# A change to a kernel

A Trainium2 kernel in Tile for eight cores. Each change is traced through the code before it is run; then its result is given, and at the end why.

## The inputs

From the reference program:

~~~python
kernel_name = 'mk_adaln_ffn_d2_seqx_r4_fa6ca3'
~~~

The reference program's inputs, by name, type and shape, before any split over the cores:

~~~text
x: bfloat16 [4, 512, 512]
cond_2048: bfloat16 [4, 512]
L0_cond_W_ih: bfloat16 [512, 1536]
L0_cond_W_hh: bfloat16 [512, 1536]
L0_cond_b_ih: bfloat16 [1536]
L0_cond_b_hh: bfloat16 [1536]
L0_ffn_weight: bfloat16 [512, 512]
L0_ffn_lora_A: bfloat16 [8, 16, 512]
L0_ffn_lora_B: bfloat16 [8, 512, 16]
L0_ffn_router_w: bfloat16 [8, 512]
L1_ffn_gate_w: bfloat16 [8, 512]
L1_ffn_gate_b: bfloat16 [8]
L1_ffn_w1: bfloat16 [8, 1024, 512]
L1_ffn_b1: bfloat16 [8, 1024]
L1_ffn_w2: bfloat16 [8, 512, 512]
L1_ffn_b2: bfloat16 [8, 512]
~~~

## The kernel

This version passes the check below. Parts that the changes do not touch are left out, as marked.

~~~python
import numpy as np
from concourse import mybir
import concourse.bass as bass
from concourse.libnrt import PhysicalAddress, get_dma_mask_from_physical
from concourse.masks import make_identity
from concourse.replica_groups import logical_to_physical_core_id
F32 = mybir.dt.float32
BF = mybir.dt.bfloat16
HF = mybir.dt.float16
U32 = mybir.dt.uint32
A = mybir.ActivationFunctionType
O = mybir.AluOpType
P = 128
WARM = 24
NT = 256
N = WARM + NT
NH = N // 2
FULL = (0, 1, 0, 1, 0, 1)
SWEEPS = len(FULL) + 1
TOL = 2.0**-6
ALL = [list(range(8))]
def input_shard_spec():
    e = ("core_a", "core_b", "hbm")
    return {
        "L1_ffn_w1": (e, None, None),
        "L1_ffn_w2": (e, None, None),
    }
def kernel(tc, ins, outs):
# ... lines 29 to 36 left out
    with tc.tile_pool(name="sb", bufs=1) as sb:
        wp_cm = tc.tile_pool(name="wp", bufs=1)
        wp = wp_cm.__enter__()
        ea_cm = tc.tile_pool(name="ea", bufs=1)
        ea = ea_cm.__enter__()
        e0_cm = tc.tile_pool(name="e0", bufs=2)
        wk = e0 = e0_cm.__enter__()
        xm = sb.tile([P, 2, 512], BF, name="xm")
        xw = sb.tile([WARM, 512], BF, name="xw")
        wih = e0.tile([P, 4, 3, 4, P], BF, name="wih", bufs=1)
        whh = ea.tile([P, 4, 3, 4, P], BF, name="whh")
        def load_w(eng, dst, src, d2, gs=range(3)):
            v = src.rearrange("(k p) (g m) -> p k g m", p=P, g=3)
            d = dst[:, :, :, d2 * 2 : d2 * 2 + 2, :].rearrange("p k g a m -> p k g (a m)")
            for g in gs:
                eng.dma_start(out=d[:, :, g], in_=v[:, :, g, d2 * 256 : (d2 + 1) * 256])
# ... lines 53 to 56 left out
        bb = ea.tile([P, 1536], BF, name="bb")
        br = ea.tile([P, 3, N], BF, name="br")
# ... lines 59 to 62 left out
        crow = ea.tile([P, 512], BF, name="crow")
# ... lines 64 to 77 left out
        w1l = ea.tile([P, 4, 2, 512], BF, name="w1l")
        w2l = ea.tile([P, 4, 512], BF, name="w2l")
# ... lines 80 to 84 left out
        w0l = ea.tile([P, 4, 512], BF, name="w0l")
        nc.sync.dma_start(out=w0l[:], in_=ins["L0_ffn_weight"].rearrange("(o p) d -> p o d", p=P))
        al = ea.tile([P, 512], BF, name="al")
        nc.sync.dma_start(out=al[:], in_=ins["L0_ffn_lora_A"].rearrange("e r d -> (e r) d"))
        rg = ea.tile([16, 512], BF, name="rg")
        nc.sync.dma_start(out=rg[0:8, :], in_=ins["L0_ffn_router_w"])
        nc.sync.dma_start(out=rg[8:16, :], in_=ins["L1_ffn_gate_w"])
        gb = sb.tile([1, 8], BF, name="gb")
        nc.sync.dma_start(out=gb[:], in_=ins["L1_ffn_gate_b"][None, :])
        b1l = ea.tile([32, 256], BF, name="b1l")
        nc.sync.dma_start(out=b1l[:], in_=ins["L1_ffn_b1"].rearrange("e (i q) -> (e i) q", i=4))
        b2l = sb.tile([8, 512], BF, name="b2l")
        nc.sync.dma_start(out=b2l[:], in_=ins["L1_ffn_b2"])
        bl = ea.tile([P, 4, 8, 16], BF, name="bl")
# ... lines 99 to 102 left out
        iof = ea.tile([P, 512], HF, name="iof")
        nc.gpsimd.iota(iof[:], pattern=[[1, 512]], base=1, channel_multiplier=0, allow_small_or_imprecise_dtypes=True)
        identb = sb.tile([P, P], BF, name="identb")
        make_identity(nc, identb[:])
        identh = sb.tile([P, P], HF, name="identh")
        ones = sb.tile([1, P], BF, name="ones")
        nc.gpsimd.memset(ones[:], 1.0)
        iop = sb.tile([P, 2, 4], F32, name="iop")
# ... lines 111 to 114 left out
        io8 = sb.tile([P, 2, 8], U32, name="io8")
        nc.gpsimd.iota(io8[:], pattern=[[0, 2], [1, 8]], base=0, channel_multiplier=0)
        ioc = sb.tile([P, P], HF, name="ioc")
        nc.gpsimd.iota(ioc[:], pattern=[[1, P]], base=1, channel_multiplier=0, allow_small_or_imprecise_dtypes=True)
        onesm = sb.tile([P, P], HF, name="onesm")
        nc.gpsimd.memset(onesm[:], 1.0)
        tri = sb.tile([P, P], HF, name="tri")
# ... lines 122 to 125 left out
        ixc = ea.tile([P, 2, 4], F32, name="ixc")
        SG = sb.tile([P, 4, 8], HF, name="SG")
        xT = sb.tile([P, 4, N], BF, name="xT")
        gi = ea.tile([P, 12, N], HF, name="gi")
        bias = sb.tile([P, 16], F32, name="bias")
        brz = sb.tile([P, 12], F32, name="brz")
        Hb = [sb.tile([P, 4, N + 8], HF, name=f"H{i}") for i in range(2)]
        wsh = wp.tile([P, 6144], BF, name="wsh")
        wall = sb.tile([P, 8, 6144], BF, name="wall")
        w0T = sb.tile([P, 4, 512], BF, name="w0T")
        arT = sb.tile([P, 4, 136], BF, name="arT")
        gT = sb.tile([P, 4, 8], BF, name="gT")
        bT = sb.tile([P, 512], BF, name="bT")
        S = sb.tile([P, 4, 512], HF, name="S")
        b1g = sb.tile([P, 32], F32, name="b1g")
        b1n = sb.tile([P, 32], F32, name="b1n")
        with tc.tile_pool(name="pp", bufs=2, space=bass.MemoryType.PSUM) as pp:
            ps_cm = tc.tile_pool(name="ps", bufs=3, space=bass.MemoryType.PSUM)
            ps = ps_cm.__enter__()
            CUT = ((0, WARM + P), (WARM + P, N))
            def pst(shape, dt, name):
                return ps.tile(shape, dt, name=name, tag="ps")
            def interp(pool, crow, S, ks, ix=None):
                if ix is None:
                    ix = interp_pos(pool, crow)
                for k in ks:
                    hat(pool, ix, S, k)
                return ix
            def interp_pos(pool, crow):
                ix = pool.tile([P, 512], F32, name="ix", bufs=1)
                nc.vector.tensor_scalar(out=ix[:], in0=crow[:], scalar1=1.0, scalar2=255.5, op0=O.add, op1=O.mult)
                nc.vector.tensor_scalar(out=ix[:], in0=ix[:], scalar1=0.0, scalar2=511.0, op0=O.max, op1=O.min)
                return ix
            def hat(pool, ix, S, k):
                ta = pool.tile([P, 512], HF, name=f"ta{k // 2}", bufs=1)
                tb = pool.tile([P, 512], HF, name=f"tb{k // 2}", bufs=1)
                eng = nc.vector if k < 2 else nc.gpsimd
                eng.tensor_scalar(out=ta[:], in0=ix[:], scalar1=iop[:, 0, k : k + 1], scalar2=0.0, op0=O.add, op1=O.max)
                eng.tensor_scalar(out=tb[:], in0=ix[:], scalar1=-1.0, scalar2=iop[:, 1, k : k + 1], op0=O.mult, op1=O.add)
                if k < 2:
                    nc.vector.scalar_tensor_tensor(out=S[:, k, :], in0=tb[:], scalar=0.0, in1=ta[:], op0=O.max, op1=O.min)
                else:
                    nc.gpsimd.tensor_scalar(out=ta[:], in0=ta[:], scalar1=1.0, scalar2=None, op0=O.min)
                    nc.gpsimd.tensor_scalar(out=tb[:], in0=tb[:], scalar1=0.0, scalar2=1.0, op0=O.max, op1=O.min)
                    nc.gpsimd.tensor_tensor(out=S[:, k, :], in0=ta[:], in1=tb[:], op=O.mult)
# ... lines 171 to 175 left out
            t = pp.tile([P, 512], F32, name="dum", tag="pp")
# ... lines 177 to 180 left out
            t = pp.tile([P, 4, P], BF, name="tx", tag="pp")
# ... lines 182 to 192 left out
            t = pp.tile([P, 8], F32, name="tb", tag="pp")
# ... lines 194 to 201 left out
            bhn = ea.tile([P, 4, WARM + P], HF, name="bhn")
# ... lines 203 to 207 left out
            R = ea.tile([P, 4, N], HF, name="R")
            Hn = Hb[0]
            for d2 in range(2):
# ... lines 211 to 213 left out
                for gate in range(3):
                    if d2 == 1 and gate == 2:
                        t = [pp.tile([P, 512], F32, name=f"tn{dd}", tag="pp") for dd in range(2)]
# ... lines 217 to 231 left out
                z = wk.tile([P, 2, N], HF, name="z0")
                zc = wk.tile([P, 2, N], HF, name="zc0")
# ... lines 234 to 237 left out
                else:
                    nc.scalar.copy(gis(0), gp[0][2][:, :, :N])
                tm = wk.tile([P, 2, N], HF, name="tm0")
                for dd in range(2):
                    dt = d2 * 2 + dd
                    nc.vector.scalar_tensor_tensor(
                        out=tm[:, dd], in0=R[:, dt], scalar=bias[:, 8 + dt : 9 + dt], in1=gp[2][dd][:, :N], op0=O.mult, op1=O.add
                    )
                if d2 == 1:
                    nc.vector.tensor_copy(out=gis(1), in_=gp[1][2][:, :, :N])
                nc.scalar.activation(tm[:], tm[:], A.Tanh)
                if d2 == 0:
                    nc.scalar.copy(gis(2), gp[2][2][:, :, :N])
                else:
                    for dd in range(2):
                        nc.scalar.copy(gis(2)[:, dd], gp[2][dd][:, :N])
                nc.vector.tensor_tensor(out=zc[:], in0=zc[:], in1=tm[:], op=O.mult)
                for lo, hi in CUT:
                    for dd in range(2):
                        dt = d2 * 2 + dd
                        nc.vector.tensor_tensor_scan(
                            out=Hn[:, dt, lo + 1 : hi + 1], data0=z[:, dd, lo:hi], data1=zc[:, dd, lo:hi],
                            initial=Hn[:, dt, lo : lo + 1], op0=O.mult, op1=O.add,
                        )
            interp(ea, crow, S, (1,), ix)
            wshv = wsh[:, 0:4096].rearrange("p (k t i) -> p k t i", k=4, t=2)
            w2v = wsh[:, 4096:6144].rearrange("p (i h) -> p i h", i=4)
            def chunk(dst, src, ident, dt, scale=None):
                t = pp.tile([P, 512], dt, name="tw", tag="pp")
                for i in range(4):
                    nc.tensor.transpose(t[:, i * P : (i + 1) * P], src(i), ident)
                yield
                if scale is None:
                    nc.scalar.copy(dst, t[:])
                else:
                    nc.scalar.mul(dst, t[:], scale)
                yield
            def prep():
                ib, ih = identb[:], identh[:]
                for k in range(4):
                    for tw in range(2):
                        yield from chunk(wshv[:, k, tw], lambda i: w1l[:, i, tw, k * P : (k + 1) * P], ib, BF)
                for i2 in range(4):
                    yield from chunk(w2v[:, i2], lambda o: w2l[:, o, i2 * P : (i2 + 1) * P], ib, BF)
                with tc.collective(replica_groups=ALL, shared_outs=[wall[:]], sems=1, stream="w") as cc:
                    inc = cc.remote_dma_broadcast_einops(wall[:], wsh[:], remote_sem=cc.sems[0], repeat="R p f -> S p R f")
                    cc.wait_inc(cc.sems[0], inc, acquire=[wall[:]])
                for k in range(4):
                    yield from chunk(w0T[:, k], lambda o: w0l[:, o, k * P : (k + 1) * P], ib, BF)
                t = pp.tile([P, 4, 144], BF, name="ta", tag="pp")
# ... lines 288 to 290 left out
                yield
                nc.scalar.copy(arT[:], t[:, :, 0:136])
                nc.scalar.copy(gT[:], t[:, :, 136:144])
                yield
                yield from chunk(bT[:], lambda o: bl[:, o].rearrange("p e r -> p (e r)"), ib, BF, 2.0)
                t = pp.tile([P, 2, 32], BF, name="tb1", tag="pp")
                for tw in range(2):
                    nc.tensor.transpose(t[:, tw, :], b1l[:, tw::2], identb[0:32, 0:32])
                yield
                nc.scalar.mul(b1g[:], t[:, 0, :], 1.702)
                nc.scalar.activation(b1n[:], t[:, 1, :], A.Identity, bias=1.0)
                yield
                t = pp.tile([P, 12], F32, name="tb2", tag="pp")
                for m in range(12):
                    nc.tensor.matmul(t[:, m : m + 1], lhsT=bb[:, m * P : (m + 1) * P], rhs=br[:, 0 if m < 8 else 2, 0:1], start=True, stop=True)
                yield
                nc.scalar.copy(brz[:], t[:])
                yield
                for k in range(2, 4):
# ... lines 310 to 312 left out
                t = pp.tile([P, 4, 8], F32, name="tsg", tag="pp")
# ... lines 314 to 316 left out
                yield
                nc.scalar.copy(SG[:], t[:])
                yield
            ST = ea.tile([P, 4, 512], HF, name="ST")
            for k in range(2):
                ta = ea.tile([P, 512], HF, name="ta1", bufs=1)
                tb = ea.tile([P, 512], HF, name="tb1", bufs=1)
                nc.gpsimd.tensor_scalar(out=ta[:], in0=iof[:], scalar1=ixc[:, 0, k : k + 1], scalar2=0.0, op0=O.subtract, op1=O.max)
                nc.gpsimd.tensor_scalar(out=tb[:], in0=iof[:], scalar1=-1.0, scalar2=ixc[:, 1, k : k + 1], op0=O.mult, op1=O.add)
                nc.gpsimd.tensor_scalar(out=ta[:], in0=ta[:], scalar1=1.0, scalar2=None, op0=O.min)
                nc.gpsimd.tensor_scalar(out=tb[:], in0=tb[:], scalar1=0.0, scalar2=1.0, op0=O.max, op1=O.min)
                nc.gpsimd.tensor_tensor(out=ST[:, k, :], in0=ta[:], in1=tb[:], op=O.mult)
            work = prep()
# ... lines 330 to 332 left out
            for _ in range(2):
                next(work)
                next(work)
            e0_cm.__exit__(None, None, None)
            wk_cm = tc.tile_pool(name="wk1", bufs=3, reuse_waits="tile")
            wk = wk_cm.__enter__()
            ps_cm.__exit__(None, None, None)
            ps_cm = tc.tile_pool(name="psz", bufs=2, space=bass.MemoryType.PSUM, reuse_waits="tile")
            ps = ps_cm.__enter__()
            def group_mm(Ho, full, lo, hi, d2):
                w = hi - lo
                g = {}
                for gate in (0, 2, 1) if full else (2, 1):
                    t = g[gate] = ps.tile([P, 512], F32, name=f"g{gate}", tag=f"g{gate}")
                    bare = bool(full) and gate == 2
                    for dd in range(2):
                        dt = d2 * 2 + dd
                        src = gi[:, gate * 4 + dt, lo:hi] if gate < 2 else bhn[:, dt, :w]
                        if not bare:
                            nc.tensor.matmul(t[:, dd * w : (dd + 1) * w], lhsT=identh[:], rhs=src, start=dd == 0, stop=False)
                    for dd in range(2):
                        dt = d2 * 2 + dd
                        for k in range(4):
                            nc.tensor.matmul(
                                t[:, dd * w : (dd + 1) * w], lhsT=whh[:, k, gate, dt, :], rhs=Ho[:, k, lo:hi],
                                start=bare and dd == 0 and k == 0, stop=dd == 1 and k == 3,
                            )
                return {k: v[:, : 2 * w].rearrange("p (a b) -> p a b", a=2) for k, v in g.items()}
            def group_a(g, full, lo, hi, d2):
                w = hi - lo
                ds2 = slice(d2 * 2, d2 * 2 + 2)
                z = wk.tile([P, 2, 160], HF, name="z")
                zc = wk.tile([P, 2, 160], HF, name="zc")
# ... lines 366 to 368 left out
                tm = wk.tile([P, 2, 160], HF, name="tm")
                if full:
                    for dd in range(2):
                        dt = d2 * 2 + dd
                        nc.vector.scalar_tensor_tensor(
                            out=tm[:, dd, :w], in0=g[2][:, dd], scalar=bias[:, 8 + dt : 9 + dt], in1=R[:, dt, lo:hi], op0=O.add, op1=O.mult
                        )
                else:
                    nc.vector.tensor_tensor(out=tm[:, :, :w], in0=g[2], in1=R[:, ds2, lo:hi], op=O.mult)
                t2 = wk.tile([P, 2, 160], HF, name="t2")
# ... lines 379 to 381 left out
                n = wk.tile([P, 2, 160], HF, name="n")
                nc.scalar.activation(n[:, :, :w], t2[:, :, :w], A.Tanh)
                nc.scalar.activation(zc[:, :, :w], g[1], A.Sigmoid, scale=-1.0)
                nc.scalar.activation(z[:, :, :w], g[1], A.Sigmoid)
                return z, zc, n
            def group_b(zzn, Hn, lo, hi, d2):
                z, zc, n = zzn
                w = hi - lo
                mm = wk.tile([P, 2, 160], HF, name="mm")
                nc.vector.tensor_tensor(out=mm[:, :, :w], in0=zc[:, :, :w], in1=n[:, :, :w], op=O.mult)
                return mm
            def group_c(zzn, mm, Hn, lo, hi, d2):
                w = hi - lo
                for dd in range(2):
                    dt = d2 * 2 + dd
                    nc.vector.tensor_tensor_scan(
                        out=Hn[:, dt, lo + 1 : hi + 1], data0=zzn[0][:, dd, :w], data1=mm[:, dd, :w],
                        initial=Hn[:, dt, lo : lo + 1], op0=O.mult, op1=O.add,
                    )
            seq = [(s, lo, hi, d2) for s in range(SWEEPS - 1) for lo, hi in CUT for d2 in range(2)]
            pend = None
            for s, lo, hi, d2 in seq:
# ... lines 404 to 407 left out
                zzn = group_a(g, full, lo, hi, d2)
                if pend is not None:
                    group_c(*pend)
                mm = group_b(zzn, Hn, lo, hi, d2)
                pend = (zzn, mm, Hn, lo, hi, d2)
            group_c(*pend)
            sched.__exit__(None, None, None)
            ps_cm.__exit__(None, None, None)
            H = Hb[(SWEEPS - 1) % 2]
        wk_cm.__exit__(None, None, None)
        ea_cm.__exit__(None, None, None)
        la_cm = tc.tile_pool(name="la", bufs=1, reuse_waits="tile")
        sbl = la_cm.__enter__()
        wk2_cm = tc.tile_pool(name="wk2", bufs=3, reuse_waits="tile")
        wk = wk2_cm.__enter__()
        def top2(l, nm, wk=wk):
            m8 = wk.tile([P, 8], F32, name=nm + "m8")
            i8 = wk.tile([P, 8], U32, name=nm + "i8")
            nc.vector.max(m8[:], l)
            s = wk.tile([P, 2], F32, name=nm + "s")
            nc.scalar.activation(s[:, 0:1], m8[:, 1:2], A.Sigmoid, bias=m8[:, 0:1], scale=-1.0)
            nc.scalar.activation(s[:, 1:2], m8[:, 0:1], A.Sigmoid, bias=m8[:, 1:2], scale=-1.0)
            nc.vector.max_index(i8[:], m8[:], l)
            oh = wk.tile([P, 2, 8], F32, name=nm + "oh")
            nc.vector.tensor_tensor(out=oh[:], in0=io8[:], in1=i8[:, 0:2, None].broadcast_to([P, 2, 8]), op=O.is_equal)
            return s, oh
        def choose(ls, nm):
            m8 = [wk.tile([P, 8], F32, name=f"{nm}m8{t}") for t in range(2)]
            i8 = [wk.tile([P, 8], U32, name=f"{nm}i8{t}") for t in range(2)]
            s = [wk.tile([P, 2], F32, name=f"{nm}s{t}") for t in range(2)]
            oh = [wk.tile([P, 2, 8], F32, name=f"{nm}oh{t}") for t in range(2)]
            for t in range(2):
                nc.vector.max(m8[t][:], ls[t])
                nc.scalar.activation(s[t][:, 0:1], m8[t][:, 1:2], A.Sigmoid, bias=m8[t][:, 0:1], scale=-1.0)
                nc.scalar.activation(s[t][:, 1:2], m8[t][:, 0:1], A.Sigmoid, bias=m8[t][:, 1:2], scale=-1.0)
            for t in range(2):
                nc.vector.max_index(i8[t][:], m8[t][:], ls[t])
            for t in range(2):
                nc.vector.tensor_tensor(out=oh[t][:], in0=io8[:], in1=i8[t][:, 0:2, None].broadcast_to([P, 2, 8]), op=O.is_equal)
            return s, oh
        def spread(s, oh, nm):
            ws = [wk.tile([P, 2, 8], F32, name=f"{nm}ws{t}") for t in range(2)]
            w = [wk.tile([P, 8], F32, name=f"{nm}w{t}") for t in range(2)]
            for t in range(2):
                nc.vector.tensor_tensor(out=ws[t][:], in0=oh[t][:], in1=s[t][:, :, None].broadcast_to([P, 2, 8]), op=O.mult)
            for t in range(2):
                nc.vector.tensor_tensor(out=w[t][:], in0=ws[t][:, 0], in1=ws[t][:, 1], op=O.add)
            return w
        def weights(s, oh, nm, wk=wk):
            ws = wk.tile([P, 2, 8], F32, name=nm + "ws")
            nc.vector.tensor_tensor(out=ws[:], in0=oh[:], in1=s[:, :, None].broadcast_to([P, 2, 8]), op=O.mult)
            w = wk.tile([P, 8], F32, name=nm + "w")
            nc.vector.tensor_tensor(out=w[:], in0=ws[:, 0], in1=ws[:, 1], op=O.add)
            return w
        Hp = Hb[SWEEPS % 2]
        chk = sbl.tile([P, 20], F32, name="chk")
        chks = sbl.tile([P, 8, 20], F32, name="chks")
        nc.gpsimd.memset(chk[:], 0.0)
        dif = wk.tile([P, 4, NT], F32, name="dif", bufs=1)
        nc.gpsimd.tensor_tensor(
            out=dif[:], in0=H[:, :, WARM + 1 : WARM + 1 + NT], in1=Hp[:, :, WARM + 1 : WARM + 1 + NT], op=O.subtract
        )
        nc.gpsimd.tensor_copy(out=chk[:, 4:8], in_=H[:, :, N])
        nc.gpsimd.tensor_copy(out=chk[:, 8:12], in_=H[:, :, WARM])
        AxT = sbl.tile([P, NT], HF, name="AxT")
        x1T = sbl.tile([P, 4, NT], HF, name="x1T")
        yk = sbl.tile([P, 2, 512], HF, name="yk")
        wT = sbl.tile([8, NT], HF, name="wT")
        G = sbl.tile([P, 2, 8, P], HF, name="G")
        idw = sbl.tile([P, 2, P + 8], HF, name="idw")
        wsl = sbl.tile([P, 8], F32, name="wsl")
        GWT = sbl.tile([P, 2, 8, P], HF, name="GWT")
        ye = sbl.tile([P, 8, 512], HF, name="ye")
        om = sbl.tile([P, 2, 512], BF, name="om")
        GRP = ((1,), (2, 3), (4, 5, 6, 7))
        og = [sbl.tile([P, len(GRP[t % 3]), 512], BF, name=f"og{t}") for t in range(6)]
        for t in range(6):
            nc.gpsimd.memset(og[t][:], 0.0)
        with tc.tile_pool(name="ps2", bufs=1, space=bass.MemoryType.PSUM, reuse_waits="tile") as po, tc.tile_pool(
            name="ps3", bufs=6, space=bass.MemoryType.PSUM, reuse_waits="tile"
        ) as pg:
            def pgt(shape, dt, name):
                return pg.tile(shape, dt, name=name, tag="pg")
            oacc = [po.tile([P, 512], F32, name=f"oacc{i}") for i in range(2)]
            hm = H[:, :, WARM + 1 : WARM + 1 + NT]
            tsl = [slice(tt * P, (tt + 1) * P) for tt in range(2)]
            mid = tc.manual_schedule(
                engines={mybir.EngineType.DVE, mybir.EngineType.Activation, mybir.EngineType.PE}
            )
            mid.__enter__()
            la, x1, lg, yp, axs = [], [], [], [], []
            for tt in range(2):
                nc.gpsimd.tensor_copy(out=idw[:, tt, 0:P], in_=identh[:])
            def adapt(tt):
                t = pgt([P, 136], F32, "la")
                for k in range(4):
                    nc.tensor.matmul(t[:], lhsT=hm[:, k, tsl[tt]], rhs=arT[:, k, :], start=k == 0, stop=k == 3)
                la.append(t)
            def x1_x(tt):
                x1.append([])
                for o2 in range(2):
                    t = pgt([P, 2, P], F32, "x1")
                    x1[tt].append(t)
            def x1_h(tt):
                for o in range(4):
                    t = x1[tt][o // 2][:, o % 2]
                    nc.tensor.matmul(t, lhsT=identb[:], rhs=xT[:, o, WARM + tt * P : WARM + (tt + 1) * P], start=o % 2 == 0, stop=False)
                    for k in range(4):
                        nc.tensor.matmul(t, lhsT=w0T[:, k, o * P : (o + 1) * P], rhs=hm[:, k, tsl[tt]], start=False, stop=False)
# ... lines 517 to 526 left out
            for tt in range(2):
                ax = wk.tile([P, 8, 16], HF, name=f"ax{tt}")
# ... lines 529 to 532 left out
            for tt in range(2):
                t = pgt([P, P], HF, "tax")
                nc.tensor.transpose(t[:], axs[tt][:].rearrange("p e r -> p (e r)"), identh[:])
                nc.scalar.copy(AxT[:, tsl[tt]], t[:])
            for tt in range(2):
                for o in range(4):
                    nc.tensor.matmul(x1[tt][o // 2][:, o % 2], lhsT=bT[:, o * P : (o + 1) * P], rhs=AxT[:, tsl[tt]], start=False, stop=o % 2 == 1)
                nc.scalar.copy(x1T[:, 0:2, tsl[tt]], x1[tt][0][:])
                nc.vector.tensor_copy(out=x1T[:, 2:4, tsl[tt]], in_=x1[tt][1][:])
            for tt in range(2):
                for k in range(tt * 2, tt * 2 + 2):
                    nc.tensor.matmul(oacc[1][:], lhsT=hm[:, k, tsl[1]], rhs=w0T[:, k, :], start=k == 0, stop=False)
                t = pgt([P, 8], F32, "lg")
                nc.tensor.matmul(t[:], lhsT=ones[:], rhs=gb[:], start=True, stop=False)
                for k in range(4):
                    nc.tensor.matmul(t[:], lhsT=x1T[:, k, tsl[tt]], rhs=SG[:, k, :], start=False, stop=k == 3)
                lg.append(t)
            rt = choose([t[:] for t in lg], "b")
            msk = []
            for tt in range(2):
                mk = wk.tile([P, 8], HF, name=f"mk{tt}")
                nc.vector.tensor_tensor(out=mk[:], in0=rt[1][tt][:, 0], in1=rt[1][tt][:, 1], op=O.add)
                msk.append(mk)
            pm = []
            for tt in range(2):
                t = pgt([P, 512], F32, "y")
                for k in range(4):
                    nc.tensor.matmul(t[:], lhsT=x1T[:, k, tsl[tt]], rhs=S[:, k, :], start=k == 0, stop=k == 3)
                yp.append(t)
                pos = pgt([P, 8], F32, "pos")
                nc.tensor.matmul(pos[:], lhsT=tri[:], rhs=msk[tt][:], start=True, stop=tt == 0)
                if tt == 1:
                    nc.tensor.matmul(pos[:], lhsT=onesm[:], rhs=msk[0][:], start=False, stop=True)
                nc.scalar.copy(yk[:, tt], yp[tt][:])
                t = wk.tile([P, 8], F32, name=f"pm{tt}")
                nc.vector.scalar_tensor_tensor(out=t[:], in0=pos[:], scalar=1.0, in1=msk[tt][:], op0=O.add, op1=O.mult)
                pm.append(t)
                if tt == 1:
                    nc.gpsimd.tensor_copy(out=chk[:, 12:20], in_=t[:])
            nc.scalar.preload_act_table(A.Silu)
            def pick(e):
                for tt in range(2):
                    nc.vector.tensor_scalar(out=G[:, tt, e], in0=ioc[:], scalar1=pm[tt][:, e : e + 1], scalar2=None, op0=O.is_equal)
            def gather(e):
                yc = wk.tile([P, 4, P], HF, name="yc")
                for k2 in range(2):
                    t = pgt([P, 2, P], F32, "yc")
                    for kk in range(2):
                        k = k2 * 2 + kk
                        for tt in range(2):
                            nc.tensor.matmul(t[:, kk], lhsT=yk[:, tt, k * P : (k + 1) * P], rhs=G[:, tt, e], start=tt == 0, stop=tt == 1)
                    if k2 == 0 or e == 0:
                        nc.vector.tensor_copy(out=yc[:, k2 * 2 : k2 * 2 + 2], in_=t[:])
                    else:
                        nc.scalar.copy(yc[:, k2 * 2 : k2 * 2 + 2], t[:])
                return yc
            pick(0)
            yc = gather(0)
            pick(1)
            wb = spread(*rt, "b")
            for tt in range(2):
                nc.vector.tensor_copy(out=idw[:, tt, P : P + 8], in_=wb[tt][:])
            def finish_check():
                okt = wk.tile([P, 8, 14], HF, name="okt", bufs=1)
                seam = wk.tile([P, 4, 4], F32, name="seam", bufs=1)
                cv = chks[:].rearrange("p (b h) c -> p b h c", h=2)
                nc.gpsimd.memset(okt[:], 1.0)
                nc.gpsimd.tensor_tensor(out=seam[:], in0=cv[:, :, 0, 4:8], in1=cv[:, :, 1, 8:12], op=O.subtract)
                nc.gpsimd.tensor_tensor(out=seam[:], in0=seam[:], in1=seam[:], op=O.mult)
                nc.gpsimd.tensor_scalar(out=okt[:, 0:4, 0:4], in0=seam[:], scalar1=TOL * TOL, scalar2=None, op0=O.is_le)
                nc.gpsimd.tensor_scalar(out=okt[:, :, 4:6], in0=chks[:, :, 0:2], scalar1=TOL, scalar2=None, op0=O.is_le)
                nc.gpsimd.tensor_scalar(out=okt[:, :, 6:14], in0=chks[:, :, 12:20], scalar1=float(P), scalar2=None, op0=O.is_le)
                t = pgt([1, 112], F32, "okp")
                nc.tensor.matmul(t[:], lhsT=onesm[:, 0:1], rhs=okt[:].rearrange("p a b -> p (a b)"), start=True, stop=True)
                oks = wk.tile([1, 1], F32, name="oks")
                nc.vector.tensor_reduce(out=oks[:], in_=t[:], axis=mybir.AxisListType.X, op=O.add)
                nc.vector.tensor_scalar(out=bad[:], in0=oks[:], scalar1=P * 112.0, scalar2=None, op0=O.not_equal)
            bad = sb.tile([1, 1], mybir.dt.int32, name="bad")
            for e in range(8):
                w1v = wall[:, e, 0:4096].rearrange("p (k t i) -> p k t i", k=4, t=2)
                w2e = wall[:, e, 4096:6144].rearrange("p (i h) -> p i h", i=4)
                act = wk.tile([P, 4, P], HF, name="act")
                for i in range(4):
                    t = pgt([P, 2, P], F32, "hh")
                    for tw in range(2):
                        for k in range(4):
                            nc.tensor.matmul(
                                t[:, tw], lhsT=w1v[:, k, tw, i * P : (i + 1) * P], rhs=yc[:, k, :], start=k == 0, stop=k == 3
                            )
                    sg = wk.tile([P, P], HF, name="sg")
                    c = e * 4 + i
                    nc.scalar.activation(sg[:], t[:, 0], A.Silu, bias=b1g[:, c : c + 1], scale=1.702)
                    nc.vector.scalar_tensor_tensor(
                        out=act[:, i], in0=t[:, 1], scalar=b1n[:, c : c + 1], in1=sg[:], op0=O.add, op1=O.mult
                    )
                if e < 7:
                    yc = gather(e + 1)
                t = pgt([P, 2, P + 8], F32, "gwt")
                for tt in range(2):
                    nc.tensor.matmul(t[:, tt], lhsT=G[:, tt, e], rhs=idw[:, tt], start=True, stop=True)
                nc.scalar.copy(GWT[:, :, e], t[:, :, 0:P])
                nc.vector.tensor_scalar(
                    out=wsl[:, e : e + 1], in0=t[:, 0, P + e : P + e + 1], scalar1=1.0 / 1.702, scalar2=None, op0=O.mult
                )
                nc.vector.scalar_tensor_tensor(
                    out=wsl[:, e : e + 1], in0=t[:, 1, P + e : P + e + 1], scalar=1.0 / 1.702, in1=wsl[:, e : e + 1], op0=O.mult, op1=O.add
                )
                if e < 6:
                    pick(e + 2)
                if e == 7:
                    th = [pgt([P, 256], F32, "yo") for _ in range(2)]
                    for i in range(4):
                        for h in range(2):
                            nc.tensor.matmul(th[h][:], lhsT=act[:, i], rhs=w2e[:, i, h * 256 : h * 256 + 256], start=i == 0, stop=i == 3)
                else:
                    t = pgt([P, 512], F32, "yo")
                    for i in range(4):
                        nc.tensor.matmul(t[:], lhsT=act[:, i], rhs=w2e[:, i, :], start=i == 0, stop=i == 3)
# ... lines 651 to 653 left out
                elif e % 2 == 0:
                    nc.scalar.mul(ye[:, e], t[:], wsl[:, e : e + 1])
                else:
                    nc.vector.tensor_scalar(out=ye[:, e], in0=t[:], scalar1=wsl[:, e : e + 1], scalar2=None, op0=O.mult)
                if e in (1, 2):
                    nc.vector.tensor_reduce(
                        out=chk[:, e - 1 : e], in_=dif[:, e * 2 - 2 : e * 2].rearrange("p a b -> p (a b)"),
                        axis=mybir.AxisListType.X, op=O.max, apply_absolute_value=True,
                    )
                if e == 2:
                    with tc.collective(replica_groups=ALL, shared_outs=[chks[:]], sems=1, stream="c") as cc:
                        inc = cc.remote_dma_broadcast_einops(chks[:], chk[:], remote_sem=cc.sems[0], repeat="R p f -> S p R f")
                        cc.wait_inc(cc.sems[0], inc, acquire=[chks[:]])
                if e == 1:
                    for tt in range(2):
                        t = pgt([8, P], HF, "twt")
                        nc.tensor.transpose(t[:], idw[:, tt, P : P + 8], identh[:])
                        nc.scalar.copy(wT[:, tsl[tt]], t[:])
                if e == 2:
                    for tt in range(2):
                        nc.tensor.matmul(oacc[tt][:], lhsT=AxT[:, tsl[tt]], rhs=bT[:], start=False, stop=False)
                        nc.tensor.matmul(oacc[tt][:], lhsT=wT[:, tsl[tt]], rhs=b2l[:], start=False, stop=False)
                        nc.tensor.matmul(oacc[tt][:], lhsT=identb[:], rhs=xm[:, tt], start=False, stop=False)
                if e == 6:
                    finish_check()
                if e >= 1:
                    for tt in range(2):
                        nc.tensor.matmul(oacc[tt][:], lhsT=GWT[:, tt, e - 1], rhs=ye[:, e - 1], start=False, stop=False)
            for tt in range(2):
                nc.tensor.matmul(oacc[tt][:], lhsT=GWT[:, tt, 7], rhs=ye[:, 7], start=False, stop=True)
                if tt == 0:
                    nc.vector.tensor_copy(out=om[:, tt], in_=oacc[tt][:])
                else:
                    nc.scalar.copy(om[:, tt], oacc[tt][:])
            mid.__exit__(None, None, None)
            with tc.collective(replica_groups=ALL, shared_outs=[og[t][:] for t in range(6)], sems=6, stream="o") as cc:
                for arm in tc.SwitchCoreId([mybir.EngineType.Pool]):
                    base = arm.logical - arm.logical % 8
                    pas = [
                        PhysicalAddress.from_phys(logical_to_physical_core_id(base + r, arm.node_id_4), node_id=arm.node_id_4)
                        for r in range(8)
                    ]
                    masks = [get_dma_mask_from_physical(pa.phys, pas[0].phys) for pa in pas]
                    r = arm.logical % 8
                    if r == 0:
                        cc.wait_entry_barrier(synchronizes=[og[t][:] for t in range(6)])
                        for tt in range(2):
                            for q, rs in enumerate(GRP):
                                n = sum(masks[i].bit_count() for i in rs)
                                cc.wait_inc(cc.sems[tt * 3 + q], n, acquire=[og[tt * 3 + q][:]])
                    else:
                        q = [r in rs for rs in GRP].index(True)
                        for tt in range(2):
# ... lines 707 to 713 left out
            for q, rs in enumerate(GRP):
                for tt in range(2):
                    eng = nc.scalar if q == 1 else nc.sync
                    eng.dma_start(out=ov[tt, :, rs[0] : rs[-1] + 1, :], in_=og[tt * 3 + q][:])
        wk2_cm.__exit__(None, None, None)
        la_cm.__exit__(None, None, None)
        wp_cm.__exit__(None, None, None)
        flag = nc.values_load(bad[0:1, 0:1], min_val=0, max_val=1)
        with tc.If(flag != 0):
            with tc.tile_pool(name="fb", bufs=1) as fb, tc.tile_pool(name="fw", bufs=1) as wk, tc.tile_pool(
                name="fp", bufs=1, space=bass.MemoryType.PSUM
            ) as fp, tc.tile_pool(name="fq", bufs=4, space=bass.MemoryType.PSUM) as fq:
                def fqt(shape, dt, name):
                    return fq.tile(shape, dt, name=name, tag="fq")
                wi = fb.tile([P, 4, 12, P], BF, name="fwi")
                wr = fb.tile([P, 4, 12, P], BF, name="fwr")
                for d, nm in ((wi, "L0_cond_W_ih"), (wr, "L0_cond_W_hh")):
                    nc.sync.dma_start(out=d[:], in_=ins[nm].rearrange("(k p) (m c) -> p k m c", p=P, c=P))
                ca = fb.tile([4, 512], BF, name="fca")
                nc.sync.dma_start(out=ca[:], in_=ins["cond_2048"])
                xaT = fb.tile([P, 4, 16, P], BF, name="fxaT")
                hs = fb.tile([P, 4, 4, 512], HF, name="fhs")
                h = fb.tile([P, 4, 4], F32, name="fh")
                hh = fb.tile([P, 4, 4], HF, name="fhh")
                for tt in range(16):
                    xo = wk.tile([P, 512], BF, name="fxo")
# ... lines 740 to 747 left out
                nc.vector.tensor_copy(out=h[:], in_=t[:])
                nc.vector.tensor_copy(out=hh[:], in_=t[:])
                xts = xaT[:].rearrange("p k (b u) q -> p k b (u q)", b=4)
                bc = lambda a, n: a[:, :, None].broadcast_to([P, n, 4])
                with tc.For_i(0, 512) as s:
                    xt = wk.tile([P, 4, 4], BF, name="fxt")
                    nc.vector.tensor_copy(out=xt[:], in_=xts[:, :, :, bass.ds(s, 1)].rearrange("p k b o -> p k (b o)"))
                    g = fp.tile([P, 12, 4], F32, name="fg")
                    gn = fp.tile([P, 4, 4], F32, name="fgn")
                    for m in range(12):
                        for k in range(4):
                            nc.tensor.matmul(g[:, m], lhsT=wi[:, k, m], rhs=xt[:, k], start=k == 0, stop=m >= 8 and k == 3)
                        dst = g[:, m] if m < 8 else gn[:, m - 8]
                        for k in range(4):
                            nc.tensor.matmul(dst, lhsT=wr[:, k, m], rhs=hh[:, k], start=m >= 8 and k == 0, stop=k == 3)
                    rz = wk.tile([P, 8, 4], F32, name="frz")
                    nc.vector.tensor_tensor(out=rz[:], in0=g[:, 0:8], in1=bc(brz[:, 0:8], 8), op=O.add)
                    nc.scalar.activation(rz[:], rz[:], A.Sigmoid)
                    n = wk.tile([P, 4, 4], F32, name="fn")
# ... lines 767 to 773 left out
                    nc.vector.tensor_tensor(out=h[:], in0=h[:], in1=n[:], op=O.add)
                    nc.vector.tensor_copy(out=hh[:], in_=h[:])
                    nc.vector.tensor_copy(out=hs[:, :, :, bass.ds(s, 1)], in_=h[:, :, :, None])
                with tc.For_i(0, 4) as b:
                    cr = wk.tile([P, 512], BF, name="fcr")
                    nc.sync.dma_start(out=cr[:], in_=ins["cond_2048"][bass.ds(b, 1), :].broadcast_to([P, 512]))
                    Sb = fb.tile([P, 4, 512], HF, name="fS")
                    interp(wk, cr, Sb, range(4))
                    with tc.For_i(0, 4) as u:
                        tok = b * 4 + u
                        xt = wk.tile([P, 4, P], BF, name="fxt2")
                        nc.vector.tensor_copy(out=xt[:], in_=xaT[:, :, bass.ds(tok, 1), :].rearrange("p k o q -> p k (o q)"))
                        xo = wk.tile([P, 512], BF, name="fxo")
                        nc.sync.dma_start(out=xo[:], in_=xf[bass.ds(tok * P, P), :])
                        ht = wk.tile([P, 4, P], HF, name="fht")
                        hv = hs[:].rearrange("p k b (u q) -> p k (b u) q", q=P)
                        nc.vector.tensor_copy(out=ht[:], in_=hv[:, :, bass.ds(tok, 1), :].rearrange("p k o q -> p k (o q)"))
                        t = fqt([P, 136], F32, "fla")
                        for k in range(4):
                            nc.tensor.matmul(t[:], lhsT=ht[:, k], rhs=arT[:, k, :], start=k == 0, stop=k == 3)
                        w = weights(*top2(t[:, 128:136], "fa", wk), "fa", wk)
                        ax = wk.tile([P, 8, 16], HF, name="fax")
# ... lines 796 to 800 left out
                        axt = wk.tile([P, P], HF, name="faxt")
# ... lines 802 to 808 left out
                        x1t = wk.tile([P, 4, P], HF, name="fx1t")
# ... lines 810 to 814 left out
                        acc = wk.tile([P, 512], F32, name="facc")
# ... lines 816 to 820 left out
                        yt = wk.tile([P, 4, P], HF, name="fyt")
# ... lines 822 to 827 left out
                        wh = wk.tile([P, 8], HF, name="fwh")
# ... lines 829 to 831 left out
                        wt = wk.tile([8, P], HF, name="fwT")
# ... lines 833 to 837 left out
                        for e in range(8):
                            w1v = wall[:, e, 0:4096].rearrange("p (k t i) -> p k t i", k=4, t=2)
                            w2e = wall[:, e, 4096:6144].rearrange("p (i h) -> p i h", i=4)
                            act = wk.tile([P, 4, P], HF, name="fact")
                            for i in range(4):
                                t = fqt([P, 2, P], F32, "fhh2")
                                for tw in range(2):
                                    for k in range(4):
                                        nc.tensor.matmul(
                                            t[:, tw], lhsT=w1v[:, k, tw, i * P : (i + 1) * P], rhs=yt[:, k], start=k == 0, stop=k == 3
                                        )
                                sg = wk.tile([P, P], HF, name="fsg")
# ... lines 850 to 860 left out
                        ob = wk.tile([P, 512], BF, name="fob")
                        nc.vector.tensor_copy(out=ob[:], in_=acc[:])
                        nc.sync.dma_start(out=out[bass.ds(tok * P, P), :], in_=ob[:])
~~~

## The check

Each version is built for the chip and then run in the instruction-level simulator with its race detector on. The run must end, and the outputs must be finite and agree with the reference within bounds. A version can fail by a data race, a semaphore race, a deadlock, NaN or inf, wrong values, a read of memory that it has not written, or a refusal by the build. The simulator fills memory that was never written with NaN and refuses most reads of bytes that still belong to an earlier tile. Tile gives a tile its slot at its first write; tiles of one tag take their slots in the order in which the code first writes them, while other ready work may be reordered; a deadlock over slots is found when the kernel is built.

## Change 1, to the kernel above

~~~diff
--- before.py
+++ after.py
@@ -471,9 +471,9 @@
         nc.gpsimd.tensor_copy(out=chk[:, 8:12], in_=H[:, :, WARM])
         AxT = sbl.tile([P, NT], HF, name="AxT")
         x1T = sbl.tile([P, 4, NT], HF, name="x1T")
-        yk = sbl.tile([P, 2, 512], HF, name="yk")
+        yk = sbl.tile([P, 2, 512], BF, name="yk")
         wT = sbl.tile([8, NT], HF, name="wT")
-        G = sbl.tile([P, 2, 8, P], HF, name="G")
+        G = sbl.tile([P, 2, 8, P], BF, name="G")
         idw = sbl.tile([P, 2, P + 8], HF, name="idw")
         wsl = sbl.tile([P, 8], F32, name="wsl")
         GWT = sbl.tile([P, 2, 8, P], HF, name="GWT")
@@ -483,11 +483,12 @@
         og = [sbl.tile([P, len(GRP[t % 3]), 512], BF, name=f"og{t}") for t in range(6)]
         for t in range(6):
             nc.gpsimd.memset(og[t][:], 0.0)
-        with tc.tile_pool(name="ps2", bufs=1, space=bass.MemoryType.PSUM, reuse_waits="tile") as po, tc.tile_pool(
-            name="ps3", bufs=6, space=bass.MemoryType.PSUM, reuse_waits="tile"
-        ) as pg:
-            def pgt(shape, dt, name):
-                return pg.tile(shape, dt, name=name, tag="pg")
+        with tc.tile_pool(name="ps2", bufs=1, space=bass.MemoryType.PSUM, reuse_waits="tile") as po:
+            pg_cm = tc.tile_pool(name="ps3", bufs=6, space=bass.MemoryType.PSUM, reuse_waits="tile")
+            pg = pg_cm.__enter__()
+            pgs = [pg, None]
+            def pgt(shape, dt, name, w=0):
+                return pgs[w].tile(shape, dt, name=name, tag=f"pg{w}" if w else "pg")
             oacc = [po.tile([P, 512], F32, name=f"oacc{i}") for i in range(2)]
             hm = H[:, :, WARM + 1 : WARM + 1 + NT]
             tsl = [slice(tt * P, (tt + 1) * P) for tt in range(2)]
@@ -570,17 +571,37 @@
                 if tt == 1:
                     nc.gpsimd.tensor_copy(out=chk[:, 12:20], in_=t[:])
             nc.scalar.preload_act_table(A.Silu)
+            t = pgt([1, 8], F32, "cnt")
+            for tt in range(2):
+                nc.tensor.matmul(t[:], lhsT=onesm[:, 0:1], rhs=msk[tt][:], start=tt == 0, stop=tt == 1)
+            cnt = wk.tile([1, 8], mybir.dt.int32, name="cnt")
+            nc.vector.tensor_scalar(out=cnt[:], in0=t[:], scalar1=64.0, scalar2=float(P), op0=O.max, op1=O.min)
+            pg_cm.__exit__(None, None, None)
+            pg_cms = [
+                tc.tile_pool(name=f"ps{4 + i}", bufs=3, space=bass.MemoryType.PSUM, reuse_waits="tile") for i in range(2)
+            ]
+            pgs[:] = [cm.__enter__() for cm in pg_cms]
+            sreg = [nc.tensor.shape_register(e) for e in range(8)]
+            def set_columns():
+                _, vals = nc.values_load_multi_w_load_instructions(
+                    cnt[0:1, :], engines=[mybir.EngineType.PE], min_val=64, max_val=P,
+                    skip_runtime_bounds_check_because="the count is clamped to 64..128 where it is written",
+                )
+                for g in ((1, 2, 3, 4), (5, 6, 7)):
+                    nc.tensor.move_shape([sreg[e] for e in g], [[(1, vals[e])] for e in g])
+            def cols(ap, e):
+                return ap if e == 0 else ap.shape_from_register(sreg[e])
             def pick(e):
                 for tt in range(2):
                     nc.vector.tensor_scalar(out=G[:, tt, e], in0=ioc[:], scalar1=pm[tt][:, e : e + 1], scalar2=None, op0=O.is_equal)
             def gather(e):
-                yc = wk.tile([P, 4, P], HF, name="yc")
+                yc = wk.tile([P, 4, P], BF, name="yc")
                 for k2 in range(2):
                     t = pgt([P, 2, P], F32, "yc")
                     for kk in range(2):
                         k = k2 * 2 + kk
                         for tt in range(2):
-                            nc.tensor.matmul(t[:, kk], lhsT=yk[:, tt, k * P : (k + 1) * P], rhs=G[:, tt, e], start=tt == 0, stop=tt == 1)
+                            nc.tensor.matmul(cols(t[:, kk], e), lhsT=yk[:, tt, k * P : (k + 1) * P], rhs=cols(G[:, tt, e], e), start=tt == 0, stop=tt == 1)
                     if k2 == 0 or e == 0:
                         nc.vector.tensor_copy(out=yc[:, k2 * 2 : k2 * 2 + 2], in_=t[:])
                     else:
@@ -613,11 +634,11 @@
                 w2e = wall[:, e, 4096:6144].rearrange("p (i h) -> p i h", i=4)
                 act = wk.tile([P, 4, P], HF, name="act")
                 for i in range(4):
-                    t = pgt([P, 2, P], F32, "hh")
+                    t = pgt([P, 2, P], F32, "hh", 1)
                     for tw in range(2):
                         for k in range(4):
                             nc.tensor.matmul(
-                                t[:, tw], lhsT=w1v[:, k, tw, i * P : (i + 1) * P], rhs=yc[:, k, :], start=k == 0, stop=k == 3
+                                cols(t[:, tw], e), lhsT=w1v[:, k, tw, i * P : (i + 1) * P], rhs=cols(yc[:, k, :], e), start=k == 0, stop=k == 3
                             )
                     sg = wk.tile([P, P], HF, name="sg")
                     c = e * 4 + i
@@ -625,6 +646,8 @@
                     nc.vector.scalar_tensor_tensor(
                         out=act[:, i], in0=t[:, 1], scalar=b1n[:, c : c + 1], in1=sg[:], op0=O.add, op1=O.mult
                     )
+                if e == 0:
+                    set_columns()
                 if e < 7:
                     yc = gather(e + 1)
                 t = pgt([P, 2, P + 8], F32, "gwt")
@@ -686,6 +709,8 @@
                 else:
                     nc.scalar.copy(om[:, tt], oacc[tt][:])
             mid.__exit__(None, None, None)
+            for cm in reversed(pg_cms):
+                cm.__exit__(None, None, None)
             with tc.collective(replica_groups=ALL, shared_outs=[og[t][:] for t in range(6)], sems=6, stream="o") as cc:
                 for arm in tc.SwitchCoreId([mybir.EngineType.Pool]):
                     base = arm.logical - arm.logical % 8
~~~

### Trace

1. The diff, hunk by hunk.
- a: `yk` and `G` go from HF to BF; byte sizes do not change.
- b: `ps3` (6 banks, tag "pg") is entered by hand through `pg_cm`. `pgt` gains `w`, which selects a pool in `pgs` and the tag "pg" or "pg1".
- c: a new PSUM tile `cnt` [1,8] and a new SBUF int32 `cnt` [1,8] appear. `ps3` is closed and `ps4` and `ps5` are opened, 3 banks each. Eight PE shape registers are taken, and `set_columns` and `cols` are defined.
- d: `gather` makes `yc` BF, and narrows the moving operand and the output by `cols(..., e)`.
- e: the "hh" tile moves to pool 1, and its matmuls are narrowed on `t[:, tw]` and `yc[:, k, :]`.
- f: `set_columns()` is called after the hh loop of e = 0.
- g: the two pools are closed after `mid`.

2. Dtypes. `G` holds 0 or 1 from `is_equal`, which is exact in BF. `yk` is written by `nc.scalar.copy(yk[:, tt], yp[tt][:])` from fp32 PSUM, and `yc` is copied from a one-hot selection of it, so one value is rounded once to BF. The weights in `wall` are BF already. `lhsT=G[:, tt, e], rhs=idw[:, tt]` now pairs BF with HF; `lhsT=hm[...], rhs=arT[...]` is an existing pair of the same mix. The loss is about 2^-9 relative on the expert input, which gives no ground for wrong values.

3. PSUM space. `oacc0` and `oacc1` take 2 banks. `ps3` takes 6, and after its exit `ps4` and `ps5` take 3 + 3. The total is 8 of 8 banks. The widest new use is [P, 2, 136] F32 at 1088 bytes, below one 2 KiB bank. Space closes.

4. Is anything in `ps3` still needed when it closes? `la`, `x1`, `lg`, `yp` and `pos` are last read at the latest by the `pm` instruction, which precedes the exit in program order. `pick` reads `pm` from SBUF, and `spread(*rt, "b")` reads `s` and `oh` from SBUF. The new `cnt` PSUM tile is read by the `tensor_scalar` before the exit. New pools over the same banks get Tile's waits, so nothing is outstanding.

5. The count. `lhsT=onesm[:, 0:1]` [128,1] and `rhs=msk[tt][:]` [128,8] give [1,8], with start at tt=0 and stop at tt=1. `onesm` is memset to 1.0 and both `msk` tiles are written before. The clamp runs on VectorE with one PSUM input and an SBUF int32 output. The result is the number of tokens that chose each expert, held to 64..128. `set_columns` runs in e = 0 after the hh matmuls, and the first use with e ≥ 1 is `gather(e + 1)` on the next line, on the same PE stream. Values therefore exist before use. How `move_shape` is lowered is not printed; nothing visible contradicts it.

6. Does `cols` leave the dimensions consistent? For e = 1 with n columns, the moving operand `cols(G[:, tt, e], e)` has n columns and the output `cols(t[:, kk], e)` has n. In the hh matmul `yc[:, k, :]` and `t[:, tw]` likewise both have n. `lhsT` is [128,128] in both. These agree, and n ≤ 128 stays within the tile.

7. Slots in `ps4` (tag "pg", 3 banks). Let the slots be 0, 1 and 2. `gather(0)` takes slots 0 and 1 at full width, since `cols` returns `ap` at e = 0. No other w=0 tile is made before `gather(1)`; the "hh" tiles of e = 0 go to `ps5`. So `gather(1)` at k2=0 takes slot 2 and at k2=1 slot 0. Next come "gwt" in slot 1 and "yo" in slot 2. At e = 7 "gwt" and two "yo" tiles take three slots, with no further yc tile. Each producer's readers are issued on ACT or DVE without needing a later PE tile, so no cycle over slots is seen.

8. Slots in `ps5` (tag "pg1"). At e = 0 four hh tiles go to slots 0, 1, 2, 0 at full width. At e = 1 they go to 1, 2, 0, 1, and so on. Every slot therefore holds finite full-width data before a narrowed tile arrives. This matters for the columns not written; see step 10.

9. Who writes all of the yc tile for e ≥ 1? The matmul writes `cols(t[:, kk], e)`, which is columns 0..n-1 of each half. The reader is unchanged: `nc.vector.tensor_copy(out=yc[:, k2 * 2 : k2 * 2 + 2], in_=t[:])` at k2=0 and `nc.scalar.copy(yc[...], t[:])` at k2=1, over all [P, 2, 128]. Columns n..127 have no writer in this tile. The Trainium skill's page on PSUM says that a `first_mm` matmul clears bits, not data, and that bytes it does not write keep their old data; so `start=True` does not fill them either.

10. Who writes all of the hh tile for e ≥ 1? The matmul writes `cols(t[:, tw], e)`. The readers are `nc.scalar.activation(sg[:], t[:, 0], ...)` and `in0=t[:, 1]`, both over 128 columns. Columns n..127 hold an earlier hh tile's values. Arithmetically those do no harm if finite: `GWT` and `wsl` come from `G`, whose columns at or above the true count are zero, because `ioc` starts at 1 and `pm` gives positions 1..count. The garbage rows of `ye` are multiplied by 0. So F and E are not what the hh tile leads to. The read itself still touches bytes of another tile.

11. Must n fall below 128 for some e ≥ 1? Each of the 256 tokens sets two entries of `msk`, so the counts over 8 experts total 512. For n = 128 at every e from 1 to 7 the counts would need at least 7·128 = 896. Some expert therefore has n < 128 on every input; the mean is 64, where the clamp puts n = 64. With n = 64 at e = 1, the k2=0 tile in slot 2 has columns 64..127 and 192..255 unwritten. That bank's former owner is a tile of `ps3` or of an older pool over it.

12. Could the ownership be renewed by something else? No memset on the `ps4` tiles is printed, and the copy is the first reader after the narrowed matmuls. A builder that takes the register-shaped pattern at its full 128 columns would raise no build complaint, but the machine's writes cover n columns only. The check refuses most reads of bytes that still belong to an earlier tile. In the narrowed tiles the slots are reused, so such bytes are read at the first expert with n < 128.

13. Remaining places. SBUF `yc` is written in full by the copies and then read through `cols`, so its upper columns are not consumed by PE. `act` and `ye` are written in full. "gwt", "okp" and "twt" are not narrowed. Pool closing in reverse order after `mid.__exit__` follows the last copies of `oacc`, and the collective uses no PSUM in its printed lines. Lines 651 to 653 (the e == 7 scaling) are left out and their text is untouched.

14. Weighing. Space, count, dtypes and pool order close. The fault that remains is the full-width reading of partly written PSUM tiles: first `tensor_copy(... in_=t[:])` in a gather with n < 128, then the activation on `t[:, 0]`. It does not depend on the schedule. The uncertainty is how the simulator books ownership for register-shaped outputs; the data values alone would survive. The forecast is a read of bytes that belong to another tile.

Verdict before the run: it reads memory that it has not written, or goes out of bounds (chance of passing: 29 in 100).

### Result

The version read memory that it had not written, or went out of bounds.

~~~text
concourse.bass_interp.WorkerFailure: Worker process crashed during simulation: 1 (exit code 1), 2 (exit code 1), 3 (exit code 1), 4 (exit code 1), 5 (exit code 1), 6 (exit code 1), 7 (exit code 1), 8 (exit code 1)
Worker 1 raised RuntimeError: Attempt to read data for psum tensor yc_1911 (id: 120) accessed memory that's potentially conflicting with
- x1_1639 (line 491, id: 103)
(The other workers' errors are in this exception's `raised`, and on stderr.)
~~~

## Trying a fix

Steps 9 and 11 found this: yc_1911 (id 120) is the narrowed gather tile, and x1_1639 (id 103) the `ps3` tile still owning its tail. Step 10's "hh" reads have the same slip. Each narrowed tile needs its own write of columns 64..127 before its matmuls.

~~~diff
--- before.py
+++ after.py
@@ -599,4 +599,6 @@
                 for k2 in range(2):
                     t = pgt([P, 2, P], F32, "yc")
+                    if e > 0:
+                        nc.vector.memset(t[:, :, 64:P], 0.0)
                     for kk in range(2):
                         k = k2 * 2 + kk
@@ -636,4 +638,6 @@
                 for i in range(4):
                     t = pgt([P, 2, P], F32, "hh", 1)
+                    if e > 0:
+                        nc.vector.memset(t[:, :, 64:P], 0.0)
                     for tw in range(2):
                         for k in range(4):
~~~

The clamp holds n at 64 or more, so the memset and the matmuls together write all 256 columns of each narrowed tile. `start=True` clears bits and leaves the zeros in place. No PSUM is added. The memset becomes the first write and waits on DVE for the slot, but the former readers stand earlier in program order, so no cycle over slots appears. What remains uncertain is Tile's ordering of register-shaped writes and the left-out lines. Chance of passing: 77 in 100.

The patched version passed the check.

The run confirms that the two memsets close the refused read; it tested neither alone, so the "hh" one is not proven necessary, and the version was not run on a chip. The patch cures the fault that the message names: columns 64..127 become each tile's own. Since the old values there are finite and cancel, it changes no output that a chip would give. It keeps the narrowed matmuls, but adds 42 DVE instructions, 14 in `gather` and 28 for "hh", and those matmuls now wait for DVE as well. Narrowing the readers on ACT and DVE would be another place, but `lhsT=act[:, i]` is read in full, so the rest of `act` would then need a write of its own.

## Why change 1 failed

The rule comes from the message: a full-width read such as this copy's is refused where any byte is still owned by an earlier tile, and a matmul narrowed by a register takes over only the columns it writes. Before the change the matmuls wrote every "yc" and "hh" tile at full width.

On a chip (not run) little would follow from the unpatched version: PE reads `yc` through `cols`, and "hh" leftovers meet zero columns of `G`, so finite old values cancel.

The trace in hindsight. Step 9 decided it, with steps 11 and 12 supplying n < 128 and the reused bank. Step 3 is false: "The widest new use is [P, 2, 136] F32 at 1088 bytes"; "yo" in `ps4` is [P, 512] F32, 2048 bytes, exactly one bank, so space still closes. Step 4 rested for `la` on left-out lines.

Step 14's doubt about how the simulator books register-shaped outputs is settled: columns that are not written keep their earlier owner. Step 10's reads of another "hh" tile's bytes were never reached by a message; in the patched version the wide reads remain, but each reads bytes that its own tile has written.

To carry over. When a matmul's output is narrowed by a runtime count, check that every reader is narrowed too, or that the same tile, not merely the same slot, has had its remaining columns written.
